# A change to a kernel

A Trainium2 kernel in Tile. Each change is traced through the code before it is run; then its result is given, and at the end why.

## The inputs

From the reference program:

~~~python
kernel_name = 'mk_gnn_ffn_d4_gnn_r16_0d3869'
~~~

The reference program's inputs, by name, type and shape:

~~~text
x: float32 [625, 768]
src: int32 [10625]
dst: int32 [10625]
L0_gnn_W: float32 [64, 64]
L0_gnn_attn_l: float32 [1, 12, 64]
L0_gnn_attn_r: float32 [1, 12, 64]
L0_gnn_W_res: float32 [64, 64]
L0_ffn_router_w: float32 [8, 768]
L0_ffn_w1: float32 [8, 768, 192]
L0_ffn_w2: float32 [8, 192, 768]
L1_gnn_W: float32 [768, 768]
L1_gnn_b: float32 [768]
L1_ffn_norm1_w: float32 [768]
L1_ffn_norm1_b: float32 [768]
L1_ffn_qkv_w: float32 [2304, 768]
L1_ffn_qkv_b: float32 [2304]
L1_ffn_proj_w: float32 [768, 768]
L1_ffn_proj_b: float32 [768]
L1_ffn_norm2_w: float32 [768]
L1_ffn_norm2_b: float32 [768]
L1_ffn_w_gate: float32 [768, 8]
L1_ffn_W1: float32 [8, 768, 192]
L1_ffn_b1: float32 [8, 192]
L1_ffn_W2: float32 [8, 192, 768]
L1_ffn_b2: float32 [8, 768]
L2_gnn_W1: float32 [768, 768]
L2_gnn_b1: float32 [768]
L2_gnn_W2: float32 [768, 768]
L2_gnn_b2: float32 [768]
L2_ffn_phi: float32 [4, 1024, 768]
L2_ffn_w1: float32 [4, 768, 192]
L2_ffn_b1: float32 [4, 192]
L2_ffn_w2: float32 [4, 192, 768]
L2_ffn_b2: float32 [4, 768]
L3_gnn_W1: float32 [768, 2048]
L3_gnn_a1_src: float32 [4, 512]
L3_gnn_a1_dst: float32 [4, 512]
L3_gnn_b1: float32 [2048]
L3_gnn_W2: float32 [2048, 768]
L3_gnn_a2_src: float32 [1, 768]
L3_gnn_a2_dst: float32 [1, 768]
L3_gnn_b2: float32 [768]
L3_ffn_router_w: float32 [8, 768]
L3_ffn_up_w: float32 [8, 768, 192]
L3_ffn_down_w: float32 [8, 192, 768]
~~~

## The kernel

This version passes the check below. Parts that the changes do not touch are left out, as marked.

~~~python
from contextlib import ExitStack
import numpy as np
import concourse.bass as bass
import concourse.tile as tile
from concourse import mybir
# ... lines 6 to 11 stand in the diff
AX = mybir.AxisListType
N = 625
P = 125
NT = N // P
D = 768
KD = D // 128
NC = 10625 // P
NEXP = 8
FF = 192
NF = NEXP * FF // 128
BIG = 1e30
class Net:
# ... lines 24 to 32 stand in the diff
            tc.tile_pool(name="psum", bufs=4, space=bass.MemoryType.PSUM)
        )
        self.ident = self.const.tile([128, 128], F32, name="ident")
        make_identity(nc, self.ident)
        self.ones = self.const.tile([128, 128], F32, name="ones")
# ... lines 38 to 43 stand in the diff
            out=self.lower, in_=self.lower, compare_op=ALU.is_gt, fill=0.0, base=0,
            pattern=[[1, NEXP], [-1, NEXP]], channel_multiplier=0,
        )
        self.x = self.const.tile([P, NT, D], F32, name="x")
        nc.sync.dma_start(self.x, a["x"].rearrange("(t p) d -> p t d", p=P))
        self.AT = self.const.tile([P, NT, N], F32, name="AT")
        self.dinv = self.const.tile([P, NT], F32, name="dinv")
    def ps(self):
        return self.psum.tile([128, 1024], F32, tag="ps", name="ps")
    @staticmethod
    def nv(t, rows, cols=P):
        return t[:rows, 0 : NT * 128].rearrange("p (t c) -> p t c", c=128)[:, :, :cols]
    @staticmethod
    def hv(t, rows, cols=D // 2):
        return t[:rows].rearrange("p (h c) -> p h c", c=512)[:, :, :cols]
    @staticmethod
    def n3(t):
        return t.rearrange("p (t c) -> p t c", c=P)
    def copy(self, out, in_):
        self.turn ^= 1
        if self.turn:
            self.nc.vector.tensor_copy(out, in_)
        else:
            self.nc.scalar.copy(out, in_)
    def mm_nodes(self, pv, lhs, rhs):
        n = len(lhs)
        for s in (slice(0, 4), slice(4, 5)):
            for i in range(n):
                self.nc.tensor.matmul(
                    pv[:, s, :], lhs[i], rhs[i][:, s, :], start=i == 0, stop=i == n - 1
                )
# ... lines 75 to 78 left out
    def spread(self, col, rows):
        p = self.ps()
        pv = self.nv(p, rows)
        for t in range(NT):
            self.nc.tensor.transpose(
                pv[:, t, :], col(t).to_broadcast([P, rows]), self.ident[:P, :P]
            )
        return pv
    def row(self, name, cols, src=None):
        r = self.rows.tile([P, cols], F32, tag="row", name="row")
        self.nc.sync.dma_start(r, (self.a[name] if src is None else src).to_broadcast([P, cols]))
        return r
    def column(self, name, k):
        c = self.small.tile([128, k], F32, tag="column", name="column", bufs=6)
        self.nc.sync.dma_start(c, self.a[name])
        return c
    def weight(self, src, k, cols):
        w = self.wp.tile([128, k, cols], F32, tag="w", name="w")
        self.nc.sync.dma_start(w, src.rearrange("(k p) c -> p k c", p=128))
        return w
    def layernorm(self, src, dst):
        nc = self.nc
        st = self.small.tile([P, NT, 12], F32, tag="ln_st", name="ln_st")
        mv = self.small.tile([P, NT, 2], F32, tag="ln_mv", name="ln_mv")
        rstd = self.small.tile([P, NT], F32, tag="ln_r", name="ln_r")
        for t in range(NT):
            for h in range(2):
                nc.vector.bn_stats(
                    st[:, t, 6 * h : 6 * h + 6], src[:, t, h * (D // 2) : (h + 1) * (D // 2)]
                )
            nc.vector.bn_aggr(mv[:, t, :], st[:, t, :])
        nc.scalar.activation(rstd, mv[:, :, 1], AF.Sqrt, bias=self.eps[:P])
        nc.vector.reciprocal(rstd, rstd)
        for t in range(NT):
            nc.vector.tensor_scalar(
                dst[:, t, :], src[:, t, :], mv[:, t, 0:1], rstd[:, t : t + 1],
                ALU.subtract, ALU.mult,
            )
    def transposed(self, src, dst, scale=None, bias=None):
        nc = self.nc
        for k in range(dst.shape[1]):
            pv = self.nv(self.ps(), 128)
            for t in range(NT):
                nc.tensor.transpose(
                    pv[:, t, :], src[:, t, k * 128 : (k + 1) * 128], self.ident[:P, :P]
                )
            if scale is None:
                self.copy(self.n3(dst[:, k, :]), pv)
            else:
                nc.vector.tensor_scalar(
# ... lines 129 to 168 stand in the diff
            at = self.AT[:, t, t * P : (t + 1) * P]
            nc.gpsimd.tensor_tensor(at, at, self.ident[:P, :P], ALU.add)
        p = self.ps()
        for t in range(NT):
            self.mm(
                p[:P, t : t + 1],
                [self.AT[:, s, t * P : (t + 1) * P] for s in range(NT)],
                [self.ones[:P, 0:1]] * NT,
            )
        nc.scalar.activation(self.dinv, p[:P, 0:NT], AF.Sqrt)
        nc.vector.reciprocal(self.dinv, self.dinv)
    def neighbour_mask(self, pool):
        nc = self.nc
        mb = pool.tile([P, NT, N], BF16, name="mb")
        for t in range(NT):
            pv = self.nv(self.ps(), P)
            for s in range(NT):
                nc.tensor.transpose(
                    pv[:, s, :], self.AT[:, s, t * P : (t + 1) * P], self.ident[:P, :P]
                )
            nc.vector.tensor_scalar(self.n3(mb[:, t, :]), pv, 0.5, -BIG, ALU.is_lt, ALU.mult)
        return mb
    def gat_prepare(self, pool, mb, a1, a2, H):
        nc = self.nc
        m = pool.tile([P, NT, H], F32, name="gat_m")
        with self.tc.tile_pool(name="junk", bufs=2) as jp:
            for h in range(H):
                pv = self.spread(lambda t: a1[:, t, h : h + 1], P)
                for t in range(NT):
                    junk = jp.tile([P, N], F32, name="junk")
                    nc.vector.tensor_tensor_reduce(
                        self.n3(junk), pv, self.n3(mb[:, t, :]), 1.0, -3e38, ALU.add, ALU.max,
                        m[:, t, h : h + 1],
                    )
        u = pool.tile([P, NT, H], F32, name="gat_u")
        v = pool.tile([P, NT, H], F32, name="gat_v")
        b1 = pool.tile([P, NT, H], F32, name="gat_b1")
        nc.vector.tensor_tensor(u, m, a2, ALU.add)
        nc.vector.scalar_tensor_tensor(m, u, 0.2, u, ALU.mult, ALU.max)
        nc.vector.tensor_tensor(u, a2, m, ALU.subtract)
        nc.vector.scalar_tensor_tensor(v, a2, 0.2, m, ALU.mult, ALU.subtract)
        nc.vector.tensor_scalar(b1, a1, 0.2, None, ALU.mult)
        return u, v, b1
    def gat_weights(self, ptp, tmpp, a1, uvb, h):
        nc = self.nc
        u, v, b1 = uvb
        uv = self.spread(lambda t: u[:, t, h : h + 1], P)
        vv = self.spread(lambda t: v[:, t, h : h + 1], P)
        w = ptp.tile([P, NT, N], F32, tag="gat_w", name="gat_w")
        for s in range(NT):
            tmp = tmpp.tile([P, N], F32, tag="gat_t", name="gat_t")
            nc.scalar.activation(self.n3(tmp), vv, AF.Identity, bias=b1[:, s, h : h + 1])
            nc.vector.scalar_tensor_tensor(
                self.n3(w[:, s, :]), uv, a1[:, s, h : h + 1], self.n3(tmp), ALU.add, ALU.max
            )
        wf = w.rearrange("p t n -> p (t n)")
        nc.vector.tensor_scalar(wf, wf, 0.0, None, ALU.min)
        nc.scalar.activation(wf, wf, AF.Exp)
# ... lines 227 to 288 stand in the diff
                        p[:, t, :],
                        [w[:, s, t * P : (t + 1) * P] for s in range(NT)],
                        [ft[:, s, h, :] for s in range(NT)],
                    )
                rden = self.small.tile([P, NT, 1], F32, tag="rden", name="rden")
                nc.vector.tensor_scalar(rden, p[:, :, DH : DH + 1], 1e-16, None, ALU.max)
                nc.vector.reciprocal(rden, rden)
                o = tmpp.tile([P, NT, DH], F32, tag="o", name="o")
                nc.vector.tensor_tensor(
                    o, p[:, :, 0:DH], rden.to_broadcast([P, NT, DH]), ALU.mult
                )
                hs = slice(h * DH, (h + 1) * DH)
                nc.gpsimd.tensor_tensor(o, o, res[:, :, hs], ALU.add)
# ... lines 302 to 307 stand in the diff
        nc.sync.dma_start(rw, self.a[router].rearrange("(k p) e -> p k e", p=128))
        p = self.ps()[:P, 0 : NT * NEXP].rearrange("p (t e) -> p t e", e=NEXP)
        for t in range(NT):
            self.mm(
                p[:, t, :],
                [xT[:, k, t * P : (t + 1) * P] for k in range(KD)],
                [rw[:, k, :] for k in range(KD)],
            )
        sp = self.small
        lg = sp.tile([P, NT, NEXP], F32, tag="lg", name="lg")
        nc.vector.tensor_copy(lg, p)
        c4 = [P, NT, NEXP, NEXP]
        mine = lg.unsqueeze(3).to_broadcast(c4)
        other = lg.unsqueeze(2).to_broadcast(c4)
        gt = sp.tile(c4, F32, tag="gt", name="gt", bufs=1)
        eq = sp.tile(c4, F32, tag="eq", name="eq", bufs=1)
        nc.vector.tensor_tensor(gt, other, mine, ALU.is_gt)
        nc.vector.tensor_tensor(eq, other, mine, ALU.is_equal)
        nc.vector.tensor_tensor(
            eq.rearrange("p t e f -> p t (e f)"), eq.rearrange("p t e f -> p t (e f)"),
            self.lower[:P].rearrange("p e f -> p (e f)").unsqueeze(1).to_broadcast(
                [P, NT, NEXP * NEXP]
            ),
            ALU.mult,
        )
        nc.vector.tensor_tensor(gt, gt, eq, ALU.add)
        rank = sp.tile([P, NT, NEXP], F32, tag="rank", name="rank")
        nc.vector.tensor_reduce(rank, gt, AX.X, ALU.add)
        top = sp.tile([P, NT, 1], F32, tag="top", name="top")
        nc.vector.tensor_reduce(top, lg, AX.X, ALU.max)
        nc.vector.tensor_tensor(lg, lg, top.to_broadcast([P, NT, NEXP]), ALU.subtract)
        nc.scalar.activation(lg, lg, AF.Exp)
        den = sp.tile([P, NT, 1], F32, tag="den", name="den")
        if over_all:
            nc.vector.tensor_reduce(den, lg, AX.X, ALU.add)
        nc.vector.scalar_tensor_tensor(
            lg.rearrange("p t e -> p (t e)"), rank.rearrange("p t e -> p (t e)"), 1.5,
            lg.rearrange("p t e -> p (t e)"), ALU.is_lt, ALU.mult,
        )
        if not over_all:
            nc.vector.tensor_reduce(den, lg, AX.X, ALU.add)
        nc.vector.reciprocal(den, den)
        nc.vector.tensor_tensor(lg, lg, den.to_broadcast([P, NT, NEXP]), ALU.mult)
        pv = self.nv(self.ps(), NEXP)
        for t in range(NT):
            nc.tensor.transpose(pv[:, t, :], lg[:, t, :], self.ident[:P, :P])
        gT = pool.tile([NEXP, N], F32, name="gT")
        nc.vector.tensor_copy(self.n3(gT), pv)
        return gT
    def experts(self, xT, router, over_all, w1, w2, gelu, b1=None, b2=None, last=False):
        nc, tc, a, x = self.nc, self.tc, self.a, self.x
        with tc.tile_pool(name="moe", bufs=1) as big, tc.tile_pool(name="moe_t", bufs=2) as tp:
            sel = big.tile([NEXP, NEXP * FF], F32, name="sel")
            nc.gpsimd.memset(sel, 1.0)
            nc.gpsimd.affine_select(
                out=sel, in_=sel, compare_op=ALU.is_ge, fill=0.0, base=0,
                pattern=[[1, NEXP * FF]], channel_multiplier=-FF,
            )
            nc.gpsimd.affine_select(
                out=sel, in_=sel, compare_op=ALU.is_ge, fill=0.0, base=FF - 1,
                pattern=[[-1, NEXP * FF]], channel_multiplier=FF,
            )
            bc = self.column(b1, NF) if b1 else None
            if b2:
                b2t = big.tile([NEXP, D], F32, name="b2t")
                nc.sync.dma_start(b2t, a[b2])
            gT = self.gates(big, xT, router, over_all)
            hg = big.tile([128, NF, N], F32, name="hg")
            for c in range(NF):
                if c % 4 == 0:
                    w = self.weight(a[w1][:, c * 128 : c * 128 + 512], KD, 512)
                cs = slice(c % 4 * 128, c % 4 * 128 + 128)
# ... lines 380 to 390 left out
            for j in range(3):
                cs = slice(j * 256, (j + 1) * 256)
# ... lines 393 to 405 left out
    def ffn(self, *args, **kw):
        with self.tc.tile_pool(name="ffn", bufs=1) as fp:
            xT = fp.tile([128, KD, N], F32, name="xT")
            with self.tc.tile_pool(name="ffn_n", bufs=1) as np_:
                xn = np_.tile([P, NT, D], F32, name="xn")
# ... lines 411 to 413 left out
    def L0_ffn(self):
# ... lines 415 to 417 left out
    def project(self, hT, w, hs):
        nc = self.nc
        for j in range(2):
            cs = slice(j * 384, (j + 1) * 384)
            wt = self.weight(self.a[w][:, cs], KD, 384)
            for t in range(NT):
                p = self.ps()[:P, 0:384]
                self.mm(
                    p,
                    [hT[:, k, t * P : (t + 1) * P] for k in range(KD)],
                    [wt[:, k, :] for k in range(KD)],
                )
                nc.vector.tensor_scalar(hs[:, t, cs], p, self.dinv[:, t : t + 1], None, ALU.mult)
    def gather(self, hs, bias):
        nc, x = self.nc, self.x
        b = self.row(bias, D)
        for t in range(NT):
            pv = self.hv(self.ps(), P)
            for j in range(2):
                self.mm(
                    pv[:, j, :],
                    [self.AT[:, s, t * P : (t + 1) * P] for s in range(NT)],
                    [hs[:, s, j * 384 : (j + 1) * 384] for s in range(NT)],
                )
            xv = x[:, t, :].rearrange("p (h c) -> p h c", c=384)
            nc.vector.scalar_tensor_tensor(
                xv, pv, self.dinv[:, t : t + 1], xv, ALU.mult, ALU.add
            )
            nc.gpsimd.tensor_tensor(x[:, t, :], x[:, t, :], b, ALU.add)
    def L1_gnn(self):
        with self.tc.tile_pool(name="g1", bufs=1) as gp:
            xn = gp.tile([P, NT, D], F32, name="xn")
            xT = gp.tile([128, KD, N], F32, name="xT")
# ... lines 451 to 455 left out
    def L2_gnn(self):
        nc = self.nc
        with self.tc.tile_pool(name="g2", bufs=1) as gp, self.tc.tile_pool(name="g2t", bufs=2) as tp:
            xn = gp.tile([P, NT, D], F32, name="xn")
            xT = gp.tile([128, KD, N], F32, name="xT")
# ... lines 461 to 469 left out
            for k in range(KD):
# ... lines 471 to 476 left out
                tmp = tp.tile([128, N], F32, tag="tmp", name="tmp")
# ... lines 478 to 481 left out
    def L1_ffn(self):
        nc, tc, a, x = self.nc, self.tc, self.a, self.x
        H, DH = 12, 64
        with tc.tile_pool(name="f1", bufs=1) as fp:
# ... lines 486 to 488 left out
            with ExitStack() as ctx:
# ... lines 490 to 494 left out
                with tc.tile_pool(name="f1n", bufs=1) as np_:
# ... lines 496 to 500 left out
                for j in range(2):
# ... lines 502 to 504 left out
                    for t in range(NT):
# ... lines 506 to 511 left out
                        cs = slice(j * 384, (j + 1) * 384)
# ... lines 513 to 516 left out
                ptp = ctx.enter_context(tc.tile_pool(name="probsT", bufs=2))
                for c in range(H // 2):
# ... lines 519 to 528 left out
                    for i in range(2):
                        pv = self.nv(self.ps(), 128)
                        cs = slice(c % 2 * 128, c % 2 * 128 + 128)
# ... lines 532 to 536 left out
                    for r in range(2):
# ... lines 538 to 540 left out
                        for t in range(NT):
# ... lines 542 to 544 left out
                            st = self.small.tile([P, 3], F32, tag="sm", name="sm", bufs=4)
# ... lines 546 to 566 left out
                for j in range(2):
                    cs = slice(j * 384, (j + 1) * 384)
# ... lines 569 to 580 left out
            with tc.tile_pool(name="f1m", bufs=1) as mp:
                zT = mp.tile([128, KD, N], F32, name="zT")
                nw, nb = self.column("L1_ffn_norm2_w", KD), self.column("L1_ffn_norm2_b", KD)
                with tc.tile_pool(name="f1z", bufs=1) as zp:
# ... lines 585 to 591 left out
    def L2_ffn(self):
        nc, tc, a, x = self.nc, self.tc, self.a, self.x
        NE, NS, HF = 4, 1024, 96
        with ExitStack() as ctx:
            big = ctx.enter_context(tc.tile_pool(name="f2", bufs=1))
            rm = big.tile([P, NT, NE], F32, name="rm")
            Z = big.tile([HF + 1, NE, 2, N], F32, name="Z")
            with ExitStack() as c1:
                b1 = c1.enter_context(tc.tile_pool(name="f2e", bufs=1))
                ltp = c1.enter_context(tc.tile_pool(name="f2l", bufs=11))
                tp = c1.enter_context(tc.tile_pool(name="f2t", bufs=2))
                xn = b1.tile([P, NT, D], F32, name="xn")
                xT = b1.tile([128, KD, N], F32, name="xT")
# ... lines 605 to 607 left out
                for e in range(NE):
# ... lines 609 to 615 left out
                    for g in range(2):
# ... lines 617 to 620 left out
                        for j in range(4):
# ... lines 622 to 627 left out
                            st = self.small.tile([128, 3], F32, tag="sm2", name="sm2", bufs=4)
# ... lines 629 to 686 left out
            HW = D // 2 + 1
            acc = ap.tile([P, NT, 2, HW], F32, name="acc")
# ... lines 689 to 727 left out
    def attend_dots(self, tp, h, row, dst):
        junk = tp.tile(list(h.shape), F32, tag="dot", name="dot")
# ... lines 730 to 732 left out
    def L3_gnn(self):
        nc, tc, a, x = self.nc, self.tc, self.a, self.x
        H, HD = 4, 512
        HH = HD // 2
        K2 = H * HD // 128
        with ExitStack() as ctx:
            big = ctx.enter_context(tc.tile_pool(name="g3", bufs=1))
            x2T = big.tile([128, K2, N], F32, name="x2T")
            with ExitStack() as c1:
                hp = c1.enter_context(tc.tile_pool(name="g3h", bufs=1))
                hh = hp.tile([P, NT, H, 2, HH + 1], F32, name="hh")
                nc.gpsimd.memset(hh[:, :, :, 0, HH : HH + 1], 1.0)
                a1 = hp.tile([P, NT, H], F32, name="a1")
                a2 = hp.tile([P, NT, H], F32, name="a2")
                with tc.tile_pool(name="g3x", bufs=1) as xp, tc.tile_pool(
                    name="g3t", bufs=2
                ) as tp:
                    xT = xp.tile([128, KD, N], F32, name="xT")
                    with tc.tile_pool(name="g3n", bufs=1) as np_:
                        xn = np_.tile([P, NT, D], F32, name="xn")
# ... lines 753 to 772 left out
                with tc.tile_pool(name="g3m", bufs=1) as mp:
                    mb = self.neighbour_mask(mp)
                    uvb = self.gat_prepare(hp, mb, a1, a2, H)
                ptp = c1.enter_context(tc.tile_pool(name="g3w", bufs=2))
                tmpp = c1.enter_context(tc.tile_pool(name="g3tmp", bufs=2))
                for h in range(H):
                    w = self.gat_weights(ptp, tmpp, a1, uvb, h)
                    b = self.row(None, HD, a["L3_gnn_b1"][:, h * HD : (h + 1) * HD])
                    for t in range(NT):
                        ns = slice(t * P, (t + 1) * P)
                        p = self.ps()
# ... lines 784 to 790 left out
                        rden = self.small.tile([P, 1], F32, tag="rden1", name="rden1")
                        nc.vector.tensor_scalar(rden, p[:P, HH : HH + 1], 1e-16, None, ALU.add)
                        nc.vector.reciprocal(rden, rden)
                        z = tmpp.tile([P, HD], F32, tag="z", name="z")
                        nc.vector.scalar_tensor_tensor(
                            z.rearrange("p (c f) -> p c f", c=2), pv, rden,
                            b.rearrange("p (c f) -> p c f", c=2), ALU.mult, ALU.add,
                        )
                        m = tmpp.tile([P, HD], F32, tag="zm", name="zm")
                        nc.vector.tensor_scalar(m, z, 0.0, None, ALU.min)
                        nc.scalar.activation(m, m, AF.Exp)
                        nc.vector.tensor_scalar(z, z, 0.0, -1.0, ALU.max, ALU.add)
                        nc.gpsimd.tensor_tensor(z, z, m, ALU.add)
                        tv = self.ps()[:, 0:512].rearrange("p (k c) -> p k c", c=128)[:, :, :P]
                        for k in range(4):
                            nc.tensor.transpose(
                                tv[:, k, :], z[:, k * 128 : (k + 1) * 128], self.ident[:P, :P]
                            )
                        self.copy(x2T[:, 4 * h : 4 * h + 4, ns], tv)
            hp = ctx.enter_context(tc.tile_pool(name="g3b", bufs=1))
            tp = ctx.enter_context(tc.tile_pool(name="g3bt", bufs=2))
            h2 = hp.tile([P, NT, 2, 385], F32, name="h2")
            nc.gpsimd.memset(h2[:, :, 0, 384:385], 1.0)
            for j in range(4):
                w = self.weight(a["L3_gnn_W2"][:, j * 192 : (j + 1) * 192], K2, 192)
                for t in range(NT):
                    p = self.ps()[:P, 0:192]
# ... lines 818 to 822 left out
                    self.copy(h2[:, t, j // 2, j % 2 * 192 : j % 2 * 192 + 192], p)
            a1 = hp.tile([P, NT, 1], F32, name="a1b")
            a2 = hp.tile([P, NT, 1], F32, name="a2b")
            for n, dst in (("L3_gnn_a2_src", a1), ("L3_gnn_a2_dst", a2)):
                r = self.row(n, D).rearrange("p (c f) -> p c f", c=2)
                for t in range(NT):
                    self.attend_dots(tp, h2[:, t, :, 0:384], r, dst[:, t, :])
            mb = self.neighbour_mask(hp)
            uvb = self.gat_prepare(hp, mb, a1, a2, 1)
            w = self.gat_weights(hp, tp, a1, uvb, 0)
            b = self.row("L3_gnn_b2", D)
            for t in range(NT):
                ns = slice(t * P, (t + 1) * P)
                p = self.ps()
                for c, cols in ((0, 385), (1, 384)):
                    self.mm(
                        p[:P, 512 * c : 512 * c + cols],
                        [w[:, s, ns] for s in range(NT)],
                        [h2[:, s, c, 0:cols] for s in range(NT)],
                    )
                rden = self.small.tile([P, 1], F32, tag="rden1", name="rden1")
                nc.vector.tensor_scalar(rden, p[:P, 384:385], 1e-16, None, ALU.add)
                nc.vector.reciprocal(rden, rden)
                xv = x[:, t, :].rearrange("p (h c) -> p h c", h=2)
                nc.vector.scalar_tensor_tensor(
                    xv, self.hv(p, P), rden, xv, ALU.mult, ALU.add
# ... lines 849 to 855 stand in the diff
    def cols(v):
        return v.reshape(-1, 128).T
    def wide(w):
        return w.transpose(1, 0, 2).reshape(w.shape[1], -1)
    def tall(w):
        return w.reshape(-1, w.shape[-1])
    qkv_b = i["L1_ffn_qkv_b"]
    return {
        "x": i["x"],
        "src": i["src"].reshape(P, NC),
        "dst": i["dst"].reshape(P, NC),
        "L0_gnn_WT": i["L0_gnn_W"].T,
        "L0_gnn_W_resT": i["L0_gnn_W_res"].T,
        "L0_gnn_attn_l": i["L0_gnn_attn_l"].reshape(1, D),
        "L0_gnn_attn_r": i["L0_gnn_attn_r"].reshape(1, D),
        "L0_ffn_router": i["L0_ffn_router_w"].T,
        "L0_ffn_w1": wide(i["L0_ffn_w1"]),
        "L0_ffn_w2": tall(i["L0_ffn_w2"]),
        "L1_gnn_W": i["L1_gnn_W"],
        "L1_gnn_b": i["L1_gnn_b"].reshape(1, D),
# ... lines 876 to 878 left out
        "L1_ffn_qkv_b": qkv_b.reshape(1, 3 * D),
        "L1_ffn_qk_b": cols(qkv_b[: 2 * D]),
        "L1_ffn_proj_wT": i["L1_ffn_proj_w"].T,
        "L1_ffn_proj_b": i["L1_ffn_proj_b"].reshape(1, D),
# ... lines 883 to 892 left out
        "L2_gnn_b2": i["L2_gnn_b2"].reshape(1, D),
# ... lines 894 to 903 left out
        "L3_gnn_a2_src": i["L3_gnn_a2_src"].reshape(1, D),
        "L3_gnn_a2_dst": i["L3_gnn_a2_dst"].reshape(1, D),
        "L3_gnn_b2": i["L3_gnn_b2"].reshape(1, D),
# ... lines 907 to 910 left out
def kernel(**inputs):
# ... lines 912 to 921 left out
    out = nc.dram_tensor("out_x", (N, D), F32, kind="ExternalOutput").ap()
    with tile.TileContext(nc) as tc, ExitStack() as ctx:
# ... lines 924 to 928 left out
~~~

## The check

Each version is built for the chip and then run in the instruction-level simulator with its race detector on. The run must end, and the outputs must be finite and agree with the reference within bounds. A version can fail by a data race, a semaphore race, a deadlock, NaN or inf, wrong values, a read of memory that it has not written, or a refusal by the build. The simulator fills memory that was never written with NaN and refuses most reads of bytes that still belong to an earlier tile. Tile gives a tile its slot at its first write; tiles of one tag take their slots in the order in which the code first writes them, while other ready work may be reordered; a deadlock over slots is found when the kernel is built. The race detector takes semaphore waits and drains, with what follows from them, as order. Queue order serves between TensorE's matmuls and transposes, except in the row-tile case below; on another engine it does not order a compute instruction's write after an earlier compute instruction's read, whatever the distance. It also counts as data races, when nothing orders them, two engines on one PSUM bank and 32-partition quadrant, reads included; two matmuls from different row tiles of one tiling mode into one bank and quadrant; and two Pool instructions in which different Q7 cores both read or both write the same 16 partitions, the cores being counted from each operand's start partition. A wait on an engine's compute instruction covers its earlier compute instructions. Most reads of SBUF or PSUM bytes last written under another tensor's name are refused, padding included.

## Change 1, to the kernel above

~~~diff
--- before.py
+++ after.py
@@ -6,6 +6,7 @@
 from concourse.masks import make_identity
 F32 = mybir.dt.float32
 BF16 = mybir.dt.bfloat16
+F16 = mybir.dt.float16
 I32 = mybir.dt.int32
 AF = mybir.ActivationFunctionType
 ALU = mybir.AluOpType
@@ -24,9 +25,9 @@
     def __init__(self, ctx, tc, a, out):
         self.tc, self.nc, self.a, self.out = tc, tc.nc, a, out
         self.turn = 0
+        self.ctx = ctx
         nc = self.nc
         self.const = ctx.enter_context(tc.tile_pool(name="const", bufs=1))
-        self.wp = ctx.enter_context(tc.tile_pool(name="w", bufs=4))
         self.small = ctx.enter_context(tc.tile_pool(name="small", bufs=2))
         self.rows = ctx.enter_context(tc.tile_pool(name="rows", bufs=2))
         self.psum = ctx.enter_context(
@@ -38,6 +39,8 @@
         nc.vector.memset(self.ones, 1.0)
         self.eps = self.const.tile([128, 1], F32, name="eps")
         nc.vector.memset(self.eps, 1e-5)
+        self.tiny = self.const.tile([128, 1], F32, name="tiny")
+        nc.vector.memset(self.tiny, 2.0**-60)
         self.lower = self.const.tile([128, NEXP, NEXP], F32, name="lower")
         nc.gpsimd.memset(self.lower, 1.0)
         nc.gpsimd.affine_select(
@@ -129,40 +132,14 @@
                     self.n3(dst[:, k, :]), pv, scale[:, k : k + 1], bias[:, k : k + 1],
                     ALU.mult, ALU.add,
                 )
-    def adjacency(self):
-        nc, tc = self.nc, self.tc
-        G = 17
-        with tc.tile_pool(name="edges", bufs=1) as ep, tc.tile_pool(name="onehot", bufs=2) as op:
-            ei = ep.tile([P, 2, NC], I32, name="ei")
-            for i, n in enumerate(("src", "dst")):
-                nc.sync.dma_start(ei[:, i, :], self.a[n])
-            ef = ep.tile([P, 2, NC], F32, name="ef")
-            nc.vector.tensor_copy(ef, ei)
-            iota = ep.tile([P, N], F32, name="iota")
-            nc.gpsimd.iota(
-                iota, pattern=[[1, N]], base=0, channel_multiplier=0,
-                allow_small_or_imprecise_dtypes=True,
-            )
-            for g in range(NC // G):
-                oh = op.tile([P, 2, G, N], BF16, name="oh")
-                for c in range(G):
-                    for i in range(2):
-                        nc.vector.tensor_scalar(
-                            oh[:, i, c, :], iota, ef[:, i, g * G + c : g * G + c + 1], None,
-                            ALU.is_equal,
-                        )
-                for st in range(NT):
-                    pv = self.nv(self.ps(), P)
-                    self.mm_nodes(
-                        pv,
-                        [oh[:, 0, c, st * P : (st + 1) * P] for c in range(G)],
-                        [self.n3(oh[:, 1, c, :]) for c in range(G)],
-                    )
-                    at = self.n3(self.AT[:, st, :])
-                    if g == 0:
-                        nc.scalar.copy(at, pv)
-                    else:
-                        nc.vector.tensor_tensor(at, at, pv, ALU.add)
+    def open_weights(self):
+        self.wp = self.ctx.enter_context(self.tc.tile_pool(name="w", bufs=4, side="right"))
+    def log_counts(self, lc, pool):
+        nc = self.nc
+        none = pool.tile([P, NT, N], F32, tag="gat_w", name="none")
+        nc.vector.tensor_scalar(none, self.AT, 0.5, -BIG, ALU.is_lt, ALU.mult)
+        nc.scalar.activation(lc, self.AT, AF.Ln, bias=self.tiny[:P])
+        nc.vector.tensor_tensor(lc, lc, none, ALU.add)
     def add_loops(self):
         nc = self.nc
         for t in range(NT):
@@ -227,62 +204,256 @@
         nc.gpsimd.tensor_tensor(wf, wf, self.AT.rearrange("p t n -> p (t n)"), ALU.mult)
         return w
     def L0_gnn(self):
-        nc, tc, x = self.nc, self.tc, self.x
+        nc, tc, a, x = self.nc, self.tc, self.a, self.x
         H, DH = 12, 64
+        NW = N + 1
         with ExitStack() as ctx:
             big = ctx.enter_context(tc.tile_pool(name="g0", bufs=1))
-            mb = self.neighbour_mask(big)
-            wb = big.tile([128, 256], F32, name="wb")
-            nc.gpsimd.memset(wb, 0.0)
-            for i, n in enumerate(("L0_gnn_WT", "L0_gnn_W_resT")):
-                for j in range(2):
-                    nc.sync.dma_start(
-                        wb[64 * j : 64 * j + 64, 128 * i + 64 * j : 128 * i + 64 * j + 64],
-                        self.a[n],
-                    )
             ft = big.tile([P, NT, H, DH + 1], F32, name="ft")
             res = big.tile([P, NT, D], F32, name="res")
-            a1 = big.tile([P, NT, H], F32, name="a1")
-            a2 = big.tile([P, NT, H], F32, name="a2")
             nc.gpsimd.memset(ft[:, :, :, DH : DH + 1], 1.0)
-            with tc.tile_pool(name="g0x", bufs=1) as xp, tc.tile_pool(name="g0t", bufs=2) as tp:
-                xn = xp.tile([P, NT, D], F32, name="xn")
-                xT = xp.tile([128, KD, N], F32, name="xT")
-                self.layernorm(x, xn)
-                self.transposed(xn, xT)
-                al, ar = self.row("L0_gnn_attn_l", D), self.row("L0_gnn_attn_r", D)
+            al = big.tile([P, NT, 2, H], F32, name="al")
+            mb = big.tile([P, NT, N], BF16, name="mb")
+            lc = big.tile([P, NT, N], F32, name="lc")
+            m = big.tile([P, NT, H], F32, name="gat_m")
+            scp = ctx.enter_context(tc.tile_pool(name="g0s", bufs=3))
+            rowp = ctx.enter_context(tc.tile_pool(name="g0r", bufs=2))
+            dram = ctx.enter_context(
+                tc.tile_pool(name="g0d", bufs=1, space=bass.MemoryType.DRAM)
+            )
+            alT = dram.tile([2 * H, N], F32, name="alT")
+            with ExitStack() as c1:
+                ep = c1.enter_context(tc.tile_pool(name="edges", bufs=1, side="right"))
+                op = c1.enter_context(tc.tile_pool(name="onehot", bufs=4, side="right"))
+                cp = c1.enter_context(tc.tile_pool(name="counts", bufs=2, side="right"))
+                xT = ep.tile([128, KD, N], F32, name="xT")
+                ei = ep.tile([P, 2, NC], I32, name="ei")
+                for i, n in enumerate(("src", "dst")):
+                    nc.scalar.dma_start(ei[:, i, :], a[n])
+                ef = ep.tile([P, 2, NC], F32, name="ef")
+                nc.vector.tensor_copy(ef, ei)
+                src = ef[:, 0, :]
+                key = ep.tile([P, NC], F32, name="key")
+                wt = ep.tile([P, NC], F32, name="wt")
+                tmp = ep.tile([P, NC], F32, name="etmp")
+                nc.vector.tensor_scalar(key, src, P - 0.5, float(-P), ALU.is_gt, ALU.mult)
+                nc.vector.tensor_tensor(key, key, src, ALU.add)
+                nc.vector.tensor_scalar(tmp, src, 3 * P - 0.5, float(-P), ALU.is_gt, ALU.mult)
+                nc.vector.tensor_tensor(key, key, tmp, ALU.add)
+                nc.vector.tensor_scalar(wt, src, P - 0.5, 4095.0, ALU.is_gt, ALU.mult)
+                for k, sign in ((2, -1), (3, 1), (4, -1)):
+                    nc.vector.tensor_scalar(
+                        tmp, src, k * P - 0.5, sign * 4095.0, ALU.is_gt, ALU.mult
+                    )
+                    nc.vector.tensor_tensor(wt, wt, tmp, ALU.add)
+                nc.vector.tensor_scalar(wt, wt, 1.0, None, ALU.add)
+                iota = ep.tile([P, NW], F16, name="iota")
+                nc.gpsimd.iota(
+                    iota, pattern=[[1, NW]], base=0, channel_multiplier=0,
+                    allow_small_or_imprecise_dtypes=True,
+                )
+                wb = ep.tile([128, KD, 260], F32, name="wb")
+                nc.gpsimd.memset(wb, 0.0)
+                w64 = ep.tile([DH, DH], F32, name="w64")
+                at64 = ep.tile([2 * H, DH], F32, name="at64")
+                for i, n in enumerate(("L0_gnn_WT", "L0_gnn_W_resT")):
+                    for j in range(2):
+                        nc.sync.dma_start(
+                            wb[64 * j : 64 * j + 64, :, 128 * i + 64 * j : 128 * i + 64 * j + 64],
+                            a[n].unsqueeze(1).to_broadcast([DH, KD, DH]),
+                        )
+                nc.sync.dma_start(w64, a["L0_gnn_WT"])
+                for i, n in enumerate(("L0_gnn_attn_l", "L0_gnn_attn_r")):
+                    nc.sync.dma_start(
+                        at64[i * H : (i + 1) * H, :], a[n].rearrange("o (h c) -> (o h) c", c=DH)
+                    )
+                def scores_map():
+                    ww = ep.tile([DH, 2, DH], F32, name="ww")
+                    att = ep.tile([DH, 2 * H], F32, name="att")
+                    p = self.ps()
+                    nc.tensor.transpose(p[:DH, 0:DH], w64, self.ident[:DH, :DH])
+                    nc.tensor.transpose(p[:DH, 64 : 64 + 2 * H], at64, self.ident[: 2 * H, : 2 * H])
+                    nc.scalar.copy(
+                        ww, p[:DH, 0:DH].unsqueeze(1).to_broadcast([DH, 2, DH])
+                    )
+                    nc.scalar.copy(att, p[:DH, 64 : 64 + 2 * H])
+                    u = self.ps()[:, 0 : 2 * H]
+                    nc.tensor.matmul(
+                        u, ww.rearrange("p a b -> p (a b)"), att, start=True, stop=True
+                    )
+                    for j in range(2):
+                        r = slice(64 * j, 64 * j + 64)
+                        nc.scalar.copy(
+                            wb[r, :, 256:260].rearrange("p k (i j) -> p k i j", j=2)[:, :, :, j],
+                            u[r].rearrange("p (i k j) -> p k i j", i=2, j=2)[:, :, :, j],
+                        )
+                st = ep.tile([P, NT, 12], F32, name="l0_st")
+                mv = ep.tile([P, NT, 2], F32, name="l0_mv")
+                rstd = ep.tile([P, NT], F32, name="l0_r")
+                def stats(t):
+                    for h in range(2):
+                        nc.vector.bn_stats(
+                            st[:, t, 6 * h : 6 * h + 6],
+                            x[:, t, h * (D // 2) : (h + 1) * (D // 2)],
+                        )
+                    nc.vector.bn_aggr(mv[:, t, :], st[:, t, :])
+                def spreads():
+                    nc.scalar.activation(rstd, mv[:, :, 1], AF.Sqrt, bias=self.eps[:P])
+                    nc.vector.reciprocal(rstd, rstd)
+                def turn(t):
+                    xn = cp.tile([P, D], F32, tag="xn", name="xn")
+                    nc.vector.tensor_scalar(
+                        xn, x[:, t, :], mv[:, t, 0:1], rstd[:, t : t + 1],
+                        ALU.subtract, ALU.mult,
+                    )
+                    pv = self.ps()[:, 0 : KD * 128].rearrange("p (k c) -> p k c", c=128)
+                    for k in range(KD):
+                        nc.tensor.transpose(
+                            pv[:, k, :P], xn[:, k * 128 : (k + 1) * 128], self.ident[:P, :P]
+                        )
+                    nc.scalar.copy(xT[:, :, t * P : (t + 1) * P], pv[:, :, :P])
+                def project(t, g):
+                    pv = self.ps()[:P].rearrange("p (k c) -> p k c", c=512)[:, :, :260]
+                    for k in range(2):
+                        nc.tensor.matmul(
+                            pv[:, k, :], xT[:, 2 * g + k, t * P : (t + 1) * P],
+                            wb[:, 2 * g + k, :], start=True, stop=True,
+                        )
+                    nc.scalar.copy(
+                        ft[:, t, 4 * g : 4 * g + 4, 0:DH].rearrange(
+                            "p (k h) c -> p k h c", h=2
+                        ),
+                        pv[:, :, 0:128].rearrange("p k (h c) -> p k h c", c=DH),
+                    )
+                    nc.scalar.copy(
+                        res[:, t, 256 * g : 256 * g + 256].rearrange("p (k c) -> p k c", c=128),
+                        pv[:, :, 128:256],
+                    )
+                    for i in range(2):
+                        nc.scalar.copy(
+                            al[:, t, i, 4 * g : 4 * g + 4].rearrange("p (k h) -> p k h", h=2),
+                            pv[:, :, 256 + 2 * i : 258 + 2 * i],
+                        )
+                def to_rows():
+                    pv = self.nv(self.ps(), 2 * H)
+                    for t in range(NT):
+                        nc.tensor.transpose(
+                            pv[:, t, :], al[:, t].rearrange("p i h -> p (i h)"),
+                            self.ident[:P, :P],
+                        )
+                    r = ep.tile([2 * H, N], F32, name="alrow")
+                    nc.scalar.copy(self.n3(r), pv)
+                    nc.sync.dma_start(alT, r)
+                pieces = {6: [scores_map]}
                 for t in range(NT):
-                    for g in range(2):
-                        p = self.ps()[:P, 0:768].rearrange("p (k c) -> p k c", c=256)
-                        for k in range(3):
-                            nc.tensor.matmul(
-                                p[:, k, :], xT[:, 3 * g + k, t * P : (t + 1) * P], wb,
-                                start=True, stop=True,
-                            )
-                        nc.vector.tensor_copy(
-                            ft[:, t, 6 * g : 6 * g + 6, 0:DH].rearrange(
-                                "p (k h) c -> p k h c", h=2
-                            ),
-                            p[:, :, 0:128].rearrange("p k (h c) -> p k h c", c=DH),
-                        )
-                        nc.scalar.copy(
-                            res[:, t, 384 * g : 384 * g + 384].rearrange(
-                                "p (k c) -> p k c", c=128
-                            ),
-                            p[:, :, 128:256],
-                        )
-                    for row, dst in ((al, a1), (ar, a2)):
-                        prod = tp.tile([P, H, DH], F32, tag="prod", name="prod")
-                        nc.gpsimd.tensor_tensor(
-                            prod, ft[:, t, :, 0:DH], row.rearrange("p (h c) -> p h c", c=DH),
-                            ALU.mult,
-                        )
-                        nc.vector.tensor_reduce(dst[:, t, :], prod, AX.X, ALU.add)
-            uvb = self.gat_prepare(big, mb, a1, a2, H)
-            ptp = ctx.enter_context(tc.tile_pool(name="g0w", bufs=2))
-            tmpp = ctx.enter_context(tc.tile_pool(name="g0tmp", bufs=3))
-            for h in range(H):
-                w = self.gat_weights(ptp, tmpp, a1, uvb, h)
+                    pieces.setdefault(18 + 2 * t, []).append(lambda t=t: stats(t))
+                pieces[28] = [spreads]
+                for t in range(NT):
+                    c = 33 + 9 * t
+                    pieces[c] = [lambda t=t: turn(t)]
+                    for g in range(3):
+                        pieces[c + 2 + 2 * g] = [lambda t=t, g=g: project(t, g)]
+                pieces[80] = [to_rows]
+                AT = self.AT
+                G = 32
+                for c0 in range(0, NC, G):
+                    cs = range(c0, min(c0 + G, NC))
+                    acc = [self.nv(self.ps(), P) for _ in range(3)]
+                    for c in cs:
+                        for piece in pieces.get(c, ()):
+                            piece()
+                        ohd = op.tile([P, NW], BF16, tag="ohd", name="ohd")
+                        nc.vector.tensor_scalar(
+                            ohd, iota, ef[:, 1, c : c + 1], wt[:, c : c + 1],
+                            ALU.is_equal, ALU.mult,
+                        )
+                        ohs = op.tile([P, 376], BF16, tag="ohs", name="ohs")
+                        nc.vector.tensor_scalar(
+                            ohs, iota[:, 0:376], key[:, c : c + 1], None, ALU.is_equal
+                        )
+                        rhs = self.n3(ohd[:, 0:N])
+                        for j in range(3):
+                            for s in (slice(0, 4), slice(4, 5)):
+                                nc.tensor.matmul(
+                                    acc[j][:, s, :], ohs[:, j * P : (j + 1) * P], rhs[:, s, :],
+                                    start=c == cs[0], stop=c == cs[-1],
+                                )
+                    first = c0 == 0
+                    for j in range(3):
+                        if j == 2:
+                            if first:
+                                nc.scalar.copy(self.n3(AT[:, 4, :]), acc[j])
+                            else:
+                                nc.vector.tensor_tensor(
+                                    self.n3(AT[:, 4, :]), self.n3(AT[:, 4, :]), acc[j], ALU.add
+                                )
+                            continue
+                        raw = cp.tile([P, N], I32, tag="raw", name="raw", bufs=3)
+                        nc.scalar.copy(self.n3(raw), acc[j])
+                        hi = cp.tile([P, N], I32, tag="hi", name="hi")
+                        nc.vector.tensor_scalar(hi, raw, 12, None, ALU.arith_shift_right)
+                        nc.vector.tensor_scalar(raw, raw, 4095, None, ALU.bitwise_and)
+                        for half, v in ((AT[:, 2 * j + 1, :], hi), (AT[:, 2 * j, :], raw)):
+                            if first:
+                                nc.vector.tensor_copy(half, v)
+                            else:
+                                nc.vector.tensor_tensor(half, half, v, ALU.add)
+            self.open_weights()
+            for t in range(NT):
+                pv = self.nv(self.ps(), P)
+                for s in range(NT):
+                    nc.tensor.transpose(
+                        pv[:, s, :], AT[:, s, t * P : (t + 1) * P], self.ident[:P, :P]
+                    )
+                nc.vector.tensor_scalar(self.n3(mb[:, t, :]), pv, 0.5, -BIG, ALU.is_lt, ALU.mult)
+            self.log_counts(lc, scp)
+            tmpp = ctx.enter_context(tc.tile_pool(name="g0tmp", bufs=2))
+            scs, uvs = {}, {}
+            al8 = big.tile([P, NT, H], F32, name="al8")
+            al2 = big.tile([P, NT, H], F32, name="al2")
+            nc.vector.tensor_scalar(al8, al[:, :, 0, :], 0.8, None, ALU.mult)
+            nc.vector.tensor_scalar(al2, al[:, :, 0, :], 0.2, None, ALU.mult)
+            def score(h):
+                r1 = rowp.tile([P, N], F32, tag="r1", name="r1")
+                nc.sync.dma_start(r1, alT[h : h + 1, :].to_broadcast([P, N]))
+                r2 = rowp.tile([P, N], F32, tag="r2", name="r2")
+                nc.sync.dma_start(r2, alT[H + h : H + h + 1, :].to_broadcast([P, N]))
+                w = scp.tile([P, NT, N], F32, tag="gat_w", name="gat_w")
+                for s in range(NT):
+                    nc.scalar.activation(
+                        w[:, s, :], r2, AF.Relu, bias=al8[:, s, h : h + 1], scale=0.8
+                    )
+                nc.gpsimd.tensor_tensor(
+                    w.rearrange("p t n -> p (t n)"), w.rearrange("p t n -> p (t n)"),
+                    lc.rearrange("p t n -> p (t n)"), ALU.add,
+                )
+                scs[h] = (w, r1)
+            def largest(h):
+                r1 = scs[h][1]
+                for t in range(NT):
+                    junk = tmpp.tile([P, N], F32, tag="junk", name="junk")
+                    nc.vector.tensor_tensor_reduce(
+                        junk, r1, mb[:, t, :], 1.0, -3e38, ALU.add, ALU.max, m[:, t, h : h + 1]
+                    )
+                u = self.small.tile([P, NT], F32, tag="gat_u", name="gat_u")
+                nc.vector.tensor_tensor(u, m[:, :, h], al[:, :, 1, h], ALU.add)
+                nc.vector.scalar_tensor_tensor(u, u, 0.2, u, ALU.mult, ALU.max)
+                nc.vector.scalar_tensor_tensor(
+                    u, al[:, :, 1, h], -0.2, u, ALU.mult, ALU.add
+                )
+                uvs[h] = self.spread(lambda t: u[:, t : t + 1], P)
+            def weights(h):
+                w = scs[h][0]
+                w4 = w.rearrange("p t (k c) -> p t k c", c=P)
+                nc.vector.tensor_tensor(
+                    w4, w4, uvs[h].unsqueeze(1).to_broadcast([P, NT, NT, P]), ALU.subtract
+                )
+                for s in range(NT):
+                    nc.scalar.activation(
+                        w[:, s, :], w[:, s, :], AF.Exp, bias=al2[:, s, h : h + 1]
+                    )
+            def gather(h):
+                w = scs[h][0]
                 p = self.ps()[:P, 0 : NT * (DH + 1)].rearrange("p (t c) -> p t c", c=DH + 1)
                 for t in range(NT):
                     self.mm(
@@ -302,6 +473,14 @@
                 nc.vector.scalar_tensor_tensor(
                     x[:, :, hs], o, 0.0, x[:, :, hs], ALU.max, ALU.add
                 )
+            for i in range(H + 3):
+                if i < H:
+                    score(i)
+                if 0 <= i - 1 < H:
+                    largest(i - 1)
+                    weights(i - 1)
+                if 0 <= i - 2 < H:
+                    gather(i - 2)
     def gates(self, pool, xT, router, over_all):
         nc = self.nc
         rw = self.small.tile([128, KD, NEXP], F32, tag="router", name="router")
@@ -849,7 +1028,7 @@
                 )
                 nc.gpsimd.tensor_tensor(x[:, t, :], x[:, t, :], b, ALU.add)
 STAGES = [
-    "adjacency", "L0_gnn", "add_loops", "L0_ffn", "L1_gnn", "L1_ffn", "L2_gnn", "L2_ffn",
+    "L0_gnn", "add_loops", "L0_ffn", "L1_gnn", "L1_ffn", "L2_gnn", "L2_ffn",
     "L3_gnn", "L3_ffn",
 ]
 def layouts(i):
~~~

### Trace

1. The hunks, in order.
- Adds `F16`.
- Stores `self.ctx`. The `w` pool (bufs=4) leaves the constructor.
- Adds `self.tiny`, a [128,1] constant.
- Drops `adjacency`. Adds `open_weights` (the `w` pool with `side="right"`) and `log_counts`.
- Rewrites `L0_gnn`. New pools are `g0s` (3 bufs, tag `gat_w`), `g0r`, a DRAM pool with `alT`, and `edges`, `onehot`, `counts` on the right side. Edge counts are packed two source blocks per PSUM accumulator. Layernorm, projection and scores run as `pieces` inside the edge loop. A skewed head loop follows.
- `STAGES` loses `"adjacency"`.

2. Weight pool. Is it used before it is opened? `open_weights()` runs in the first stage, after `c1` closes. L0_gnn itself calls no `self.weight`. The pool enters the outer `ctx` while `g0` pools are open, but it lies on the right side and they lie on the left. No printed later pool uses the right side, so each side is released last-in first-out.

3. Key and weight arithmetic. Sources run 0..624 in blocks of 125. `key` subtracts 125 above 124.5 and again above 374.5. Block 0 gives 0..124, block 1 gives 0..124, blocks 2 and 3 give 125..249, and block 4 gives 250..374. `wt` starts at 0, adds 4095 from block 1, subtracts it from block 2, adds it from block 3, subtracts it from block 4, then adds 1. The result is 1, 4096, 1, 4096, 1. So `acc[j]` holds block 2j plus 4096 times block 2j+1, and `acc[2]` holds block 4 alone, as the unpacking expects.

4. Can the packed sum overflow? G=32 columns of 125 edges give at most 4000 edges, below 4096. The largest total is 4000·4096 = 16,384,000, below 2^24, so fp32 is exact. bf16 holds 1 and 4096 exactly, and fp16 holds 0..625 exactly. `nc.scalar.copy` into I32 takes whole numbers. The shift by 12 and the mask 4095 work on int32, and the Trainium skill says the bit-vector mode is exact on the 32-bit lane. `hi` reads `raw` before the in-place mask, and Tile tracks that write-after-read. The final adds of int32 into fp32 `AT` convert small counts exactly.

5. One-hot operands. `ohd` is [P,626]; column 625 matches no destination, and the matmul reads 0:625. `ohs` has 376 columns and the last slice ends at 375. The two pointer scalars `ef` and `wt` are both F32.

6. PSUM slots. Each `ps` tile is 4 KiB, two banks, and four tiles fill eight banks. `acc` holds three and pieces have one. Groups start at c=0, 32, 64, and NC=85, so the last runs 64..84.
- `scores_map` at c=6 takes `p`, then `u`. `u` waits for `p`'s release, which comes after the ACT copies to `ww` and `att`; the `u` matmul needs those copies anyway. No cycle.
- Projects fall at 35,37,39; 44,46,48; 53,55,57; 62,64,66; 71,73,75. The one at c=64 runs before the new `acc` is first written, while the old three are being emptied. It takes the fourth slot, and each new `acc` then waits for an old evacuation, which depends on nothing later.
- `to_rows` at 80 comes after 75, and c=80 exists.

7. PSUM bits. `acc[j]` slices 0:4 lie in bank 0 and slice 4 is in bank 1. Each bank has one group, started at `cs[0]`. `project` uses a 512 stride, so each k has its own bank. The two transposes in `scores_map` share a bank but do not accumulate, and both start at row 0, so no different row tiles meet.

8. Score map. `w64` is W^T (in, out), and its transpose is (out, in). Duplicated, the matmul gives u[in, i·12+h]. The copy takes index i·12+2k+j on partition half j to `wb` column 256+2i+j, and other entries stay zero from the memset. `wb` is [128,6,260]: columns 0:128 feature blocks, 128:256 residual. `al[:, t, i, 4g:4g+4]` receives [P,2,2] from `256+2i:258+2i`. Heads 4g..4g+3 match k=2g, 2g+1. Every `wb` byte read is written by memset, DMA or this copy under that name.

9. Layernorm pieces. `stats` at 18..26, `spreads` at 28, `turn` from 33. Writers precede readers. `xT[:, :, t*P...]` is filled for all six k from the 768-column PSUM tile before `project(t, g)`.

10. Does the algebra of the weights hold? Previously the exponent was leaky(a1[s]+a2[n]) − m[n], times AT. Now `w` = relu(0.8·a2+0.8·a1)+`lc`, less `uvs` = m−0.2·a2, and `Exp` adds bias 0.2·a1. The sum is leaky − m + ln(count), since leaky z = 0.2z+0.8relu z. The factor AT has moved into `lc`.

11. NaN or inf at count 0? `Ln(0+2^-60)` is about −41.6, plus −1e30 from `none`; finite. For a target without neighbours m is about −2e29, so the exponent is −1e30+2e29 = −8e29, and exp gives 0. The denominator is clamped at 1e-16. For neighbours the exponent is at most about ln(count), so there is no overflow.

12. Head-loop slots. At i the live `gat_w` tiles are i, i−1 and i−2, three, equal to bufs=3. `score(i)` first writes before `gather(i-2)`, needing only `gather(i-3)` done, which is earlier code. `none` is free after `lc`. `r1` lives for i and i−1, two bufs. `uvs` is consumed in the same trip. i=14 does nothing.

13. DRAM round trip. `nc.sync.dma_start(alT, r)` and later `alT[h : h + 1, :].to_broadcast([P, N])` are both on the sync queue. The Trainium skill's DMA page warns that one queue does not order a read after a write. `alT` is a pool tile, however, so Tile records the dependency and waits on the completion semaphore. Row h is a1 and row H+h is a2, matching `al`'s (i h) order.

14. Operand legality. The `w4` subtract has three free dims with one PSUM input; the passing `gates` compares use three free dims also. GpSimd's add takes `w` and `lc`, both SBUF. Pool instructions all start at partition 0. Reads and writes at partition 64 in `scores_map` keep 64 partitions, and DMA writes at partition 12 carry no such limit.

15. Space, in bytes with 32-byte rounding. Left: const about 29,248, small about 6,784, rows 6,144, `g0` about 51,008, `g0s` 37,536, `g0r` 10,112; 140,832 in all. Right in the edge phase: `edges` about 28,992, `onehot` 8,192, `counts` 18,784, for a sum of 196,800. Head phase: `w` 49,152 and `g0tmp` 7,616, for a sum of 197,600. The limit is about 208 KiB, so both fit. Later stages grow by under 200 bytes; their totals cannot be formed from the printed lines.

16. Weighing. No fault was met. The riskiest new access is the broadcast read of `alT`, closed by its being a Tile pool tile whose write at c=80 precedes every `score`. Residual risk lies in the builder's acceptance of the right-side pool and the int32 operands. The forecast is that the version passes.

Verdict before the run: it passes the check (chance of passing: 80 in 100).

### Result

The version passed the check.

## Why change 1 passed

A near version produced NaN or inf:

~~~text
NonfiniteError: dt.float32@AT_83_set:[[3125, 125], [1, 3125]]_acted has 152053 nan elements, 38.925568%
~~~

From that version to this one (the hunks that bear on the fault; 5 others are left out):

~~~diff
--- before.py
+++ after.py
@@ -389,20 +389,14 @@
                                 )
                             continue
-                        raw = cp.tile([P, N], F32, tag="raw", name="raw", bufs=3)
+                        raw = cp.tile([P, N], I32, tag="raw", name="raw", bufs=3)
                         nc.scalar.copy(self.n3(raw), acc[j])
-                        ev, od = AT[:, 2 * j, :], AT[:, 2 * j + 1, :]
-                        hi = od if first else cp.tile([P, N], F32, tag="hi", name="hi")
-                        nc.vector.tensor_scalar(
-                            hi, raw, 1.0 / 4096, -0.5 + 1.0 / 4096, ALU.mult, ALU.add
-                        )
-                        nc.vector.tensor_scalar(
-                            hi, hi, 8388608.0, -8388608.0, ALU.add, ALU.add
-                        )
-                        lo = ev if first else raw
-                        nc.vector.scalar_tensor_tensor(lo, hi, -4096.0, raw, ALU.mult, ALU.add)
-                        if not first:
-                            eng = nc.vector if last else nc.gpsimd
-                            eng.tensor_tensor(od, od, hi, ALU.add)
-                            eng.tensor_tensor(ev, ev, lo, ALU.add)
+                        hi = cp.tile([P, N], I32, tag="hi", name="hi")
+                        nc.vector.tensor_scalar(hi, raw, 12, None, ALU.arith_shift_right)
+                        nc.vector.tensor_scalar(raw, raw, 4095, None, ALU.bitwise_and)
+                        for half, v in ((AT[:, 2 * j + 1, :], hi), (AT[:, 2 * j, :], raw)):
+                            if first:
+                                nc.vector.tensor_copy(half, v)
+                            else:
+                                nc.vector.tensor_tensor(half, half, v, ALU.add)
             self.open_weights()
             for t in range(NT):
~~~

The easiest place to break was the unpacking of `acc[j]`, which holds the even block's count plus 4096 times the odd block's. The code keeps it right with I32 tiles: `hi` comes from `raw, 12, None, ALU.arith_shift_right` and the low half from `raw, 4095, None, ALU.bitwise_and`. At most 4000·4096 = 16,384,000 is packed, below 2^24. The Trainium skill's VectorE pages give exact AND and logical shifts on the 32-bit lane; for these non-negative values an arithmetic right shift gives the same result as a logical one.

The near version rounded with `8388608.0, -8388608.0`. For `raw` = 0 the first step gives -0.5 + 1/4096. Adding 2^23 lands just below 2^23, where fp32 spacing is 0.5, so the sum is 8388607.5 and `hi` is -0.5, not 0. The same happens in each of the three groups, so an odd-block cell without edges ends at -1.5 (and the even half gains 2048 per group). `log_counts` then takes `AF.Ln` of a negative number.

The message counts 152053 NaN of 390625. Odd blocks hold 156250 cells; 10625 edges over all cells would leave about 152,000 of those empty if spread evenly. A cell with one edge sums to 1 - 0.5 - 0.5 = 0 and stays finite. The deciding rule is fp32 spacing, applied to the code; the message confirms it. That the NaN arises in this activation is likely, from `_acted`.

On a chip. No chip run of this version is shown, and a pass in the simulator leaves that open.

The trace in hindsight. The forecast was right. Step 4 decided it: packed totals below 2^24, then int32 shift and mask. Step 11 closed the logarithm for a zero count, which holds only because the unpacking yields exact zeros. Recounted, the block weights, the piece positions, the -8e29 exponent and the space sums of 196,800 and 197,600 bytes all stand. Step 16 ranked the `alT` read as riskiest, while the near version broke in the unpacking. The pass settles its doubts on the right-side pool and the int32 operands for the build and the simulator. Step 15's totals for later stages rested on left-out lines.

To carry over. Where packed counts are split by adding and subtracting 2^23 in fp32, test a packed value of 0: a negative addend falls below 2^23, where the spacing is 0.5, and the result need not be an integer. Check also what a later `Ln` does with it.
